# A change to a kernel

A Trainium2 kernel in raw Bass. Each change is traced through the code before it is run; then its result is given, and at the end why.

## The inputs

From the reference program:

~~~python
kernel_name = 'mk_cond_seq_d1_seqx_r2_1c7d14'
~~~

The reference program's inputs, by name, type and shape:

~~~text
x: float32 [4, 1024, 512]
cond_1024: float32 [4, 512]
L0_cond_Wm: float32 [512, 3072]
L0_cond_bm: float32 [3072]
L0_cond_Lam_re: float32 [128]
L0_cond_Lam_im: float32 [128]
L0_cond_B_re: float32 [128, 512]
L0_cond_B_im: float32 [128, 512]
L0_cond_C_re: float32 [512, 128]
L0_cond_C_im: float32 [512, 128]
L0_cond_D_diag: float32 [512]
L0_cond_log_step: float32 [128]
L0_cond_Wc: float32 [512, 1024]
L0_cond_bc: float32 [1024]
L0_cond_W1: float32 [512, 2048]
L0_cond_b1: float32 [2048]
L0_cond_W2: float32 [2048, 512]
L0_cond_b2: float32 [512]
~~~

## The kernel

This version passes the check below. Parts that the changes do not touch are left out, as marked.

~~~python
from contextlib import ExitStack
import numpy as np
import concourse.bass as bass
from concourse import mybir
F32 = mybir.dt.float32
F32R = mybir.dt.float32r
I32 = mybir.dt.int32
ALU = mybir.AluOpType
ACT = mybir.ActivationFunctionType
P = 128
BATCH, LEN, D = 4, 1024, 512
STATES = 128
TOK = 512
PER_SEQ = LEN // TOK
BLOCKS = BATCH * PER_SEQ
KD = D // P
HID = 4 * D
FT = HID // P
GROUP = 4
GROUPS = FT // GROUP
LAG = 2
EPS = 1e-5
MODS = 8
FIRST_MODS = 3
A1, S1, GA, GD, A2, S2, GB, G2 = (KD * i for i in range(8))
PARAMS = 8 * KD
SM_BIAS, SM_B1, SM_B2, SM_D, SM_RE, SM_IM, SM_STEP = 0, MODS * KD, MODS * KD + FT, MODS * KD + FT + KD, \
    MODS * KD + FT + 2 * KD, MODS * KD + FT + 2 * KD + 1, MODS * KD + FT + 2 * KD + 2
SMALLS = SM_STEP + 1
COARSE, FINE = TOK // 32, 32
ANGLES = COARSE + FINE
ROUND = 1.5 * 2.0 ** 23
# ... lines 33 to 37 left out
        part = float(np.ldexp(np.round(np.ldexp(m, b)), int(e) - b))
# ... lines 39 to 41 left out
LN2_PARTS = f32_parts(np.log(2.0), [12])
TWO_PI_PARTS = f32_parts(2 * np.pi, [10, 10])
EXP_TERMS = [1.0 / float(np.prod(np.arange(1, k + 1))) for k in range(9)]
SIN_TERMS = [(-1.0) ** k / float(np.prod(np.arange(1, 2 * k + 2))) for k in range(7)]
COS_TERMS = [(-1.0) ** k / float(np.prod(np.arange(1, 2 * k + 1))) for k in range(8)]
RSQRT_GUESS = 0x5F3759DF
def build(nc, x_in, cond_in, small_in, mod_in, b_in, c_in, w1_in, w2_in, out):
    with ExitStack() as ctx:
        def sb(name, shape, dt=F32):
            return ctx.enter_context(nc.sbuf_tensor(name, shape, dt))
        def raw(name, shape):
            with nc.sbuf_tensor(name, shape, F32) as t:
                return t
        def sem(name):
            return ctx.enter_context(nc.semaphore(name))
        w1_raw = raw("w1_raw", [P, GROUPS, KD, TOK])
        w1_lo = sb("w1_lo", [P, GROUPS, KD, TOK], F32R)
        w1_hi = sb("w1_hi", [P, GROUPS, KD, TOK], F32R)
        mod_w = raw("mod_w", [P, MODS, KD, D])
# ... lines 61 to 63 left out
        b_raw = raw("b_raw", [P, KD, 2, STATES])
        b_lo = sb("b_lo", [P, KD, 2, STATES], F32R)
        b_hi = sb("b_hi", [P, KD, 2, STATES], F32R)
        c_raw = raw("c_raw", [P, 2, D])
        c_lo = sb("c_lo", [P, 2, D], F32R)
        c_hi = sb("c_hi", [P, 2, D], F32R)
        y = sb("y", [P, 2, KD, TOK])
        t = sb("t", [P, KD, TOK])
        u2_hi = sb("u2_hi", [P, KD, TOK], F32R)
        u2_lo = sb("u2_lo", [P, KD, TOK], F32R)
        s_hi = sb("s_hi", [P, 2, TOK], F32R)
        s_lo = sb("s_lo", [P, 2, TOK], F32R)
        h_hi = sb("h_hi", [P, 2, TOK], F32R)
        h_lo = sb("h_lo", [P, 2, TOK], F32R)
        q = sb("q", [P, 2, TOK])
        r = sb("r", [P, TOK])
        small = sb("small", [P, SMALLS])
        cond = sb("cond", [P, KD, BATCH])
# ... lines 82 to 86 left out
        out_c, out_s = sb("out_c", [P, TOK]), sb("out_s", [P, TOK])
        in_c, in_s = sb("in_c", [P, TOK]), sb("in_s", [P, TOK])
        state = sb("state", [P, 2])
        col = sb("col", [P, 24])
        coli = sb("coli", [P, 1], I32)
        ramp_i = sb("ramp_i", [P, ANGLES], I32)
        ang = sb("ang", [P, 6, ANGLES])
        acc = [ctx.enter_context(nc.psum_tensor(f"acc{m}", [P, TOK], F32)) for m in range(KD)]
        hid = [ctx.enter_context(nc.psum_tensor(f"hid{m}", [P, TOK], F32)) for m in range(2)]
        aux = [ctx.enter_context(nc.psum_tensor(f"aux{m}", [P, TOK], F32)) for m in range(2)]
        mod_ps = acc[0]
        small_in_sem, cond_in_sem = sem("small_loaded"), sem("cond_loaded")
        mod_loaded = [sem(f"mod_loaded{c}") for c in range(MODS)]
        b_loaded, c_loaded = sem("b_loaded"), sem("c_loaded")
        w1_loaded = [sem(f"w1_loaded{g}") for g in range(GROUPS)]
        w2_loaded = [sem(f"w2_loaded{g}") for g in range(GROUPS)]
        x_loaded = [[sem(f"x_loaded{s}_{k}") for k in range(KD)] for s in range(2)]
        y_stored = [sem(f"y_stored{k}") for k in range(KD)]
        mean_w_set = sem("mean_w_set")
        mods_done = sem("mods_done")
        b_hi_done, c_hi_done, w1_hi_done, w2_hi_done = (sem(f"{n}_hi_done") for n in ("b", "c", "w1", "w2"))
        b_split, c_split, w1_split, w2_split = (sem(f"{n}_split") for n in ("b", "c", "w1", "w2"))
        table_step = sem("table_step")
        tables_pool = sem("tables_pool")
        table_dve = sem("table_dve")
        params_step = sem("params_step")
        half_sum = sem("half_sum")
# ... lines 114 to 139 left out
        NEWTON_FIRST, NEWTON = 1 + 3, 1 + 3 * 3
        ROT = 14
# ... lines 142 to 146 left out
            block(BLOCKS - 1, 1)
        is_last = lambda n: isinstance(n, int) and n == BLOCKS - 1
        is_first = lambda n: isinstance(n, int) and n == 0
        block = ctx.enter_context(nc.Block())
        @block.sync
        def _(sp):
            sp.dma_start(small[:], small_in).then_inc(small_in_sem, 16)
            sp.dma_start(cond[:], cond_in).then_inc(cond_in_sem, 16)
            def load_x(n, s):
                for k in range(KD):
                    if not (isinstance(n, int) and n < 2):
                        sp.wait_ge(y_stored[k], n * 16 - 16)
                    sp.dma_start(y[:, s, k, :], x_in[n, :, k, :]).then_inc(x_loaded[s][k], 16)
            def load_mod(c):
                sp.dma_start(mod_w[:, c], mod_in[c]).then_inc(mod_loaded[c], 16)
            load_x(0, 0)
            for c in range(FIRST_MODS):
                load_mod(c)
            sp.dma_start(b_raw[:], b_in).then_inc(b_loaded, 16)
            sp.dma_start(c_raw[:], c_in).then_inc(c_loaded, 16)
            for g in range(GROUPS):
                sp.dma_start(w1_raw[:, g], w1_in[g]).then_inc(w1_loaded[g], 16)
            for c in range(FIRST_MODS, MODS):
                load_mod(c)
            load_x(1, 1)
            for g in range(GROUPS):
                sp.wait_ge(mods_done, g + 1)
                sp.dma_start(w2_raw[:, g * GROUP:(g + 1) * GROUP], w2_in[:, g * GROUP:(g + 1) * GROUP])\
                    .then_inc(w2_loaded[g], 16)
            def io(n, s):
                for k in range(KD):
                    sp.wait_ge(y_out, n * KD + k + 1)
                    sp.dma_start(out[n, :, k, :], y[:, s, k, :]).then_inc(y_stored[k], 16)
            io(0, 0)
            load_x(2, 0)
            with sp.Fori(0, (BLOCKS - 4) // 2) as i:
                for j, s in ((1, 1), (2, 0)):
                    io(i * 2 + j, s)
                    load_x(i * 2 + j + 2, s)
            io(BLOCKS - 3, 1)
            load_x(BLOCKS - 1, 1)
            io(BLOCKS - 2, 0)
            io(BLOCKS - 1, 1)
            for k in range(KD):
                sp.wait_ge(y_stored[k], 16 * BLOCKS)
        @block.gpsimd
        def _(pool):
            nc.gpsimd.memset(mean_w[:], 1.0 / D).then_inc(mean_w_set, 1)
            steps = [0]
            def then(ins):
                steps[0] += 1
                ins.then_inc(table_step, 1)
                pool.wait_ge(table_step, steps[0])
            def ts(o, a, s1, s2, op0=ALU.mult, op1=ALU.add):
                then(nc.gpsimd.tensor_scalar(o, a, s1, s2, op0, op1))
            def tt(o, a, b, op):
                then(nc.gpsimd.tensor_tensor(o, a, b, op))
            c = lambda i: col[:, i:i + 1]
# ... lines 205 to 207 left out
            j = ang[:, 0]
            then(nc.gpsimd.tensor_copy(j, ramp_i[:]))
            pool.wait_ge(small_in_sem, 16)
            def exp(o, a, k, f, p):
                ts(p, a, -87.0, 88.0, ALU.max, ALU.min)
                ts(k, p, float(np.float32(1 / np.log(2.0))), ROUND)
                ts(k, k, ROUND, None, ALU.subtract, ALU.bypass)
                for part in LN2_PARTS:
                    ts(f, k, -part, None, ALU.mult, ALU.bypass)
                    tt(p, p, f, ALU.add)
                ts(f, p, EXP_TERMS[8], EXP_TERMS[7])
                for term in EXP_TERMS[6::-1]:
                    ts(f, f, p, term)
                ts(k, k, 127.0, 2.0 ** 23, ALU.add, ALU.mult)
                then(nc.gpsimd.tensor_copy(coli[:], k))
                tt(o, f, coli[:].bitcast(F32), ALU.mult)
            dt_c, r_c, th = c(0), c(1), c(2)
            exp(dt_c, step, c(3), c(4), c(5))
            tt(c(6), re, dt_c, ALU.mult)
            exp(r_c, c(6), c(3), c(4), c(5))
            tt(th, im, dt_c, ALU.mult)
            ts(c(3), th, float(np.float32(1 / (2 * np.pi))), ROUND)
            ts(c(3), c(3), ROUND, None, ALU.subtract, ALU.bypass)
# ... lines 231 to 244 left out
            ts(half, turns, float(np.float32(np.pi)), None, ALU.mult, ALU.bypass)
            w, sn, cs = ang[:, 2], ang[:, 3], ang[:, 4]
            tt(w, half, half, ALU.mult)
            for o, terms in ((sn, SIN_TERMS), (cs, COS_TERMS)):
                ts(o, w, terms[-1], terms[-2])
                for term in terms[-3::-1]:
                    tt(o, o, w, ALU.mult)
                    ts(o, o, term, None, ALU.add, ALU.bypass)
            tt(sn, sn, half, ALU.mult)
            tt(cs, cs, sn, ALU.mult)
            tt(sn, sn, sn, ALU.mult)
            ts(ang[:, 1], cs, 2.0, None, ALU.mult, ALU.bypass)
            ts(ang[:, 2], sn, -2.0, 1.0)
            tt(c(7), re, re, ALU.mult)
            tt(c(8), im, im, ALU.mult)
            tt(c(7), c(7), c(8), ALU.add)
            nc.gpsimd.memset(c(9), 0.0).then_inc(tables_pool, 1)
            for g in range(GROUPS):
                part = slice(g * GROUP, (g + 1) * GROUP)
                pool.wait_ge(w2_hi_done, g + 1)
                nc.gpsimd.tensor_tensor(w2_lo[:, part], w2_raw[:, part], w2_hi[:, part].bitcast(F32),
                                        ALU.subtract).then_inc(w2_split, 1)
        @block.tensor
        def _(pe):
            def product(dst, w_hi, w_lo, v_hi, v_lo, first, last):
                nc.tensor.matmul(dst, w_hi, v_hi, start=first, stop=False)
                nc.tensor.matmul(dst, w_hi, v_lo, start=False, stop=False)
                return nc.tensor.matmul(dst, w_lo, v_hi, start=False, stop=last)
            def modulation(c):
                pe.wait_ge(mod_loaded[c], 16)
                for kk in range(KD):
                    o = mod_ps[:, (c * KD + kk) * BATCH:(c * KD + kk + 1) * BATCH]
                    for k in range(KD):
                        last = nc.tensor.matmul(o, mod_w[:, c, k, kk * P:(kk + 1) * P], cond[:, k, :],
                                                start=(k == 0), stop=(k == KD - 1))
                last.then_inc(mods_done, 1)
            def mean(m, ln):
                pe.wait_ge(chunk_sum, m * 2 + ln + 1)
                nc.tensor.matmul(aux[0][:], mean_w[:], r[:], start=True, stop=True).then_inc(mean_ready, 1)
            def variance(m, ln):
                pe.wait_ge(square_sum, m * 2 + ln + 1)
                nc.tensor.matmul(aux[1][:], mean_w[:], r[:], start=True, stop=True).then_inc(var_ready, 1)
            def b_product(m, k):
                pe.wait_ge(u1_lo_done, m * KD + k + 1)
                for c in range(2):
                    last = product(aux[c][:], b_hi[:, k, c, :], b_lo[:, k, c, :], s_hi[:, k % 2, :],
                                   s_lo[:, k % 2, :], k == 0, k == KD - 1)
                last.then_inc(b_done, 1)
            def c_product(m, mm):
                if mm == 0:
                    pe.wait_ge(x_lo_done, m * 2 + 2)
                else:
                    if mm >= 2:
                        pe.wait_ge(y_mid, m * KD + mm - 1)
                for c in range(2):
                    part = slice(mm * P, (mm + 1) * P)
                    last = product(aux[mm % 2][:], c_hi[:, c, part], c_lo[:, c, part], s_hi[:, c, :],
                                   s_lo[:, c, :], c == 0, c == 1)
                last.then_inc(c_done, 1)
            def w1_product(n, f, half):
                if half == 0:
                    if not (is_first(n) and f < 2):
                        pe.wait_ge(h_lo_done, n * FT + f - 1)
                    if is_first(n) and f % GROUP == 0:
                        pe.wait_ge(w1_split, f // GROUP + 1)
                for k in range(half * KD // 2, (half + 1) * KD // 2):
                    if f == 0:
                        pe.wait_ge(u2_lo_done, n * KD + k + 1)
                    g, part = f // GROUP, slice(f % GROUP * P, (f % GROUP + 1) * P)
                    last = product(hid[f % 2][:], w1_hi[:, g, k, part], w1_lo[:, g, k, part], u2_hi[:, k, :],
                                   u2_lo[:, k, :], k == 0, k == KD - 1)
                if half == 1:
                    last.then_inc(w1_done, 1)
            def w2_product(n, f, half):
                if half == 0:
                    pe.wait_ge(h_lo_done, n * FT + f + 1)
                    if is_first(n) and f % GROUP == 0:
                        pe.wait_ge(w2_split, f // GROUP + 1)
                for m in range(half * KD // 2, (half + 1) * KD // 2):
                    if f == 0 and not is_first(n):
                        pe.wait_ge(y_out, n * KD - KD + m + 1)
                    part = slice(m * P, (m + 1) * P)
                    last = product(acc[m][:], w2_hi[:, f, part], w2_lo[:, f, part], h_hi[:, f % 2, :],
                                   h_lo[:, f % 2, :], f == 0, f == FT - 1)
                    if f == FT - 1:
                        last.then_inc(acc_done, 1)
                if half == 1 and f < FT - 1:
                    last.then_inc(w2_done, 1)
            pe.wait_ge(mean_w_set, 1)
            mean(0, 0)
            pe.wait_ge(cond_in_sem, 16)
            for c in range(FIRST_MODS):
                modulation(c)
            variance(0, 0)
            pe.wait_ge(b_split, 1)
            for k in range(KD):
                b_product(0, k)
            for c in range(FIRST_MODS, MODS):
                modulation(c)
            pe.wait_ge(c_split, 1)
            for mm in range(KD):
                c_product(0, mm)
            mean(0, 1)
            variance(0, 1)
            def front(m, f, quarter):
                at = (f, quarter)
                if at == (2, 3):
                    mean(m, 0)
# ... lines 353 to 388 left out
        def _(act):
            def copy(o, a):
                return nc.scalar.activation(o, a, ACT.Copy)
            def squares(m, ln):
                for k, o in enumerate((q[:, 0, :], q[:, 1, :], r[:], aux[1][:])):
                    act.wait_ge(centered, m * 2 * KD + ln * KD + k + 1)
                    nc.scalar.activation(o, t[:, k, :], ACT.Square).then_inc(squared, 1)
# ... lines 396 to 399 left out
            def s5_input(m, chunks):
                for k in chunks:
                    modulate(m, 0, k, A1, S1)
                    act.wait_ge(modulated, m * 2 * KD + k + 1)
                    if k >= 2:
                        act.wait_ge(b_done, m * KD + k - 1)
                    copy(s_hi[:, k % 2, :], t[:, k, :]).then_inc(u1_hi_done, 1)
            def states_hi(m, c):
                act.wait_ge(rot, m * ROT + (ROT - 1 if c == 0 else ROT))
                copy(s_hi[:, c, :], t[:, 2, :] if c == 0 else q[:, 0, :]).then_inc(x_hi_done, 1)
            def bias_y(m, s):
                for k in range(KD):
                    act.wait_ge(centered, m * 2 * KD + KD + k + 1)
                    nc.scalar.activation(y[:, s, k, :], y[:, s, k, :], ACT.Identity,
                                         bias=front_par[:, GB + k:GB + k + 1]).then_inc(y_biased, 1)
            def ff_input(m):
                for k in range(KD):
                    modulate(m, 1, k, A2, S2)
            def ff_input_hi(m):
                if not is_first(m):
                    act.wait_ge(w1_done, m * FT)
                for k in range(KD):
                    act.wait_ge(modulated, m * 2 * KD + KD + k + 1)
                    copy(u2_hi[:, k, :], t[:, k, :]).then_inc(u2_hi_done, 1)
            def gelu(n, f):
                act.wait_ge(w1_done, n * FT + f + 1)
                nc.scalar.activation(hid[f % 2][:], hid[f % 2][:], ACT.Gelu_apprx_tanh,
                                     bias=small[:, SM_B1 + f:SM_B1 + f + 1]).then_inc(gelu_done, 1)
            def hidden_hi(n, f):
                act.wait_ge(gelu_done, n * FT + f + 1)
                if f >= 2:
                    act.wait_ge(w2_done, n * (FT - 1) + f - 1)
                elif not is_first(n):
                    if f == 0:
                        act.wait_ge(w2_done, n * (FT - 1))
                    else:
                        act.wait_ge(acc_done, n * KD)
                copy(h_hi[:, f % 2, :], hid[f % 2][:]).then_inc(h_hi_done, 1)
            act.wait_ge(b_loaded, 16)
            copy(b_hi[:], b_raw[:]).then_inc(b_hi_done, 1)
            squares(0, 0)
            act.wait_ge(c_loaded, 16)
            copy(c_hi[:], c_raw[:]).then_inc(c_hi_done, 1)
            act.wait_ge(params_step, 3)
            s5_input(0, range(KD))
            for g in range(GROUPS):
                act.wait_ge(w1_loaded[g], 16)
                copy(w1_hi[:, g], w1_raw[:, g]).then_inc(w1_hi_done, 1)
            for c in range(2):
                states_hi(0, c)
            squares(0, 1)
            bias_y(0, 0)
            ff_input(0)
            ff_input_hi(0)
            act.wait_ge(mods_done, MODS)
            for g in range(GROUPS):
                part = slice(g * GROUP, (g + 1) * GROUP)
                act.wait_ge(w2_loaded[g], 16)
                copy(w2_hi[:, part], w2_raw[:, part]).then_inc(w2_hi_done, 1)
            def feed_forward(n, s):
                m = n + 1
# ... lines 461 to 484 left out
        def _(dve):
            def tt(o, a, b, op):
                return nc.vector.tensor_tensor(o, a, b, op)
            def add(o, a, b):
                return tt(o, a, b, ALU.add)
            def sub(o, a, b):
                return tt(o, a, b, ALU.subtract)
            def mul(o, a, b):
                return tt(o, a, b, ALU.mult)
            def low(o, whole, hi):
                return sub(o, whole, hi.bitcast(F32))
            def feature_sum(m, s, ln):
                for h in range(2):
                    if ln == 0:
                        for k in (2 * h, 2 * h + 1):
                            dve.wait_ge(x_loaded[s][k], (m - s) * 8 + 16)
                    else:
                        dve.wait_ge(y_mid, m * KD + 2 * h + 2)
                    add(q[:, h, :], y[:, s, 2 * h, :], y[:, s, 2 * h + 1, :]).then_inc(half_sum, 1)
                dve.wait_ge(half_sum, m * 4 + ln * 2 + 2)
                add(r[:], q[:, 0, :], q[:, 1, :]).then_inc(chunk_sum, 1)
            def center(m, s, ln):
                dve.wait_ge(mean_ready, m * 2 + ln + 1)
                for k in range(KD):
                    sub(t[:, k, :], y[:, s, k, :], aux[0][:]).then_inc(centered, 1)
                dve.wait_ge(squared, m * 2 * KD + ln * KD + 2)
                add(q[:, 0, :], q[:, 0, :], q[:, 1, :]).then_inc(square_pair, 1)
                dve.wait_ge(squared, m * 2 * KD + ln * KD + KD)
                add(r[:], r[:], aux[1][:]).then_inc(square_pair, 1)
                dve.wait_ge(square_pair, m * 4 + ln * 2 + 2)
                nc.vector.scalar_tensor_tensor(r[:], r[:], EPS * KD, q[:, 0, :], ALU.add, ALU.add)\
                    .then_inc(square_sum, 1)
            def rsqrt(m, ln, part):
                v, e = aux[1][:], q[:, 1, :]
                at = [m * 2 * NEWTON + ln * NEWTON + (0 if part == 0 else NEWTON_FIRST)]
                def then(ins):
                    at[0] = at[0] + 1
                    ins.then_inc(newton, 1)
                    dve.wait_ge(newton, at[0])
                if part == 0:
                    dve.wait_ge(var_ready, m * 2 + ln + 1)
                    then(nc.vector.tensor_scalar(r[:].bitcast(I32), v.bitcast(I32), -0.5, float(RSQRT_GUESS),
                                                 ALU.mult, ALU.add))
                for _ in range(1 if part == 0 else 2):
                    then(mul(e, r[:], r[:]))
                    then(nc.vector.scalar_tensor_tensor(e, e, -0.5, v, ALU.mult, ALU.mult))
                    then(nc.vector.scalar_tensor_tensor(r[:], e, 1.5, r[:], ALU.add, ALU.mult))
            def normalize(m, ln):
                for k in range(KD):
                    mul(t[:, k, :], t[:, k, :], r[:]).then_inc(normed, 1)
            def s5_input_lo(m, s, chunks):
                for k in chunks:
                    dve.wait_ge(u1_hi_done, m * KD + k + 1)
                    low(s_lo[:, k % 2, :], t[:, k, :], s_hi[:, k % 2, :]).then_inc(u1_lo_done, 1)
                    nc.vector.scalar_tensor_tensor(y[:, s, k, :], t[:, k, :], front_par[:, GD + k:GD + k + 1],
                                                   y[:, s, k, :], ALU.mult, ALU.add).then_inc(skip_added, 1)
            def rotate_in(m):
                dve.wait_ge(b_done, m * KD + KD)
                dve.wait_ge(skip_added, m * KD + KD)
                z = [t[:, k, :] for k in range(KD)]
                mul(z[0], in_c[:], aux[0][:]).then_inc(rot, 1)
                mul(z[2], in_s[:], aux[1][:]).then_inc(rot, 1)
                mul(z[1], in_c[:], aux[1][:]).then_inc(rot, 1)
                mul(z[3], in_s[:], aux[0][:]).then_inc(rot, 1)
                dve.wait_ge(rot, m * ROT + 2)
                sub(z[0], z[0], z[2]).then_inc(rot, 1)
                dve.wait_ge(rot, m * ROT + 4)
                add(z[1], z[1], z[3]).then_inc(rot, 1)
            def recur(m, starts):
                z = [t[:, k, :] for k in range(KD)]
                if not starts:
                    dve.wait_ge(carried, m * 2)
                for c in range(2):
                    dve.wait_ge(rot, m * ROT + 5 + c)
                    nc.vector.tensor_tensor_scan(z[c], col[:, 1:2].to_broadcast([P, TOK]), z[c],
                                                 0.0 if starts else state[:, c:c + 1],
                                                 ALU.mult, ALU.add).then_inc(rot, 1)
            def rotate_out(m):
# ... lines 563 to 581 left out
                dve.wait_ge(x_hi_done, m * 2 + 2)
                low(s_lo[:, 1, :], q[:, 0, :], s_hi[:, 1, :]).then_inc(x_lo_done, 1)
            def residual(m, s, k):
                dve.wait_ge(c_done, m * KD + k + 1)
                nc.vector.scalar_tensor_tensor(y[:, s, k, :], aux[k % 2][:], front_par[:, GA + k:GA + k + 1],
                                               y[:, s, k, :], ALU.mult, ALU.add).then_inc(y_mid, 1)
            def ff_input_lo(m):
                for k in range(KD):
                    dve.wait_ge(u2_hi_done, m * KD + k + 1)
                    low(u2_lo[:, k, :], t[:, k, :], u2_hi[:, k, :]).then_inc(u2_lo_done, 1)
            def hidden_lo(n, f):
                dve.wait_ge(h_hi_done, n * FT + f + 1)
                low(h_lo[:, f % 2, :], hid[f % 2][:], h_hi[:, f % 2, :]).then_inc(h_lo_done, 1)
            def output(n, s):
                for k in range(KD):
                    dve.wait_ge(acc_done, n * KD + k + 1)
                    dve.wait_ge(y_biased, n * KD + k + 1)
                    nc.vector.scalar_tensor_tensor(y[:, s, k, :], acc[k][:], gate_now[:, k:k + 1], y[:, s, k, :],
                                                   ALU.mult, ALU.add).then_inc(y_out, 1)
            def modulation(c, o, extra=0.0):
                ps = mod_ps[:, c * KD * BATCH:(c + 1) * KD * BATCH].rearrange("p (k b) -> p k b", b=BATCH)
                bias = small[:, SM_BIAS + c * KD:SM_BIAS + (c + 1) * KD].unsqueeze(2).to_broadcast([P, KD, BATCH])
                return nc.vector.scalar_tensor_tensor(o, ps, extra, bias, ALU.add, ALU.add)
            def wide(i):
                return small[:, i:i + KD].unsqueeze(2).to_broadcast([P, KD, BATCH])
            def par(i):
                return params[:, :, i:i + KD].rearrange("p b k -> p k b")
            feature_sum(0, 0, 0)
            center(0, 0, 0)
            dve.wait_ge(b_hi_done, 1)
            low(b_lo[:], b_raw[:], b_hi[:]).then_inc(b_split, 1)
            rsqrt(0, 0, 0)
            rsqrt(0, 0, 1)
            normalize(0, 0)
            dve.wait_ge(c_hi_done, 1)
            low(c_lo[:], c_raw[:], c_hi[:]).then_inc(c_split, 1)
            dve.wait_ge(mods_done, FIRST_MODS)
            modulation(0, par(S1))
            modulation(1, par(A1), 1.0)
            modulation(2, par(GA)).then_inc(params_step, 1)
            dve.wait_ge(params_step, 1)
            mul(par(GD), par(GA), wide(SM_D)).then_inc(params_step, 1)
            dve.wait_ge(params_step, 2)
            nc.vector.tensor_copy(front_par[:, 0:A2], params[:, 0, 0:A2]).then_inc(params_step, 1)
            dve.wait_ge(params_step, 3)
            s5_input_lo(0, 0, range(KD))
            dve.wait_ge(tables_pool, 1)
            def grid(i, coarse):
                if coarse:
                    return ang[:, i, 0:COARSE].unsqueeze(2).to_broadcast([P, COARSE, FINE])
                return ang[:, i, COARSE:ANGLES].unsqueeze(1).to_broadcast([P, COARSE, FINE])
            def as_grid(o):
                return o.rearrange("p (a b) -> p a b", b=FINE)
            steps = [0]
            def then(ins):
                steps[0] += 1
                ins.then_inc(table_dve, 1)
                dve.wait_ge(table_dve, steps[0])
            def c(i):
                return col[:, i:i + 1]
            mul(as_grid(out_c[:]), grid(2, True), grid(2, False)).then_inc(table_dve, 1)
            mul(as_grid(in_c[:]), grid(1, True), grid(1, False)).then_inc(table_dve, 1)
            mul(as_grid(out_s[:]), grid(1, True), grid(2, False)).then_inc(table_dve, 1)
            mul(as_grid(in_s[:]), grid(2, True), grid(1, False)).then_inc(table_dve, 1)
            steps[0] = 4
            dve.wait_ge(table_dve, 4)
            then(sub(out_c[:], out_c[:], in_c[:]))
            then(add(out_s[:], out_s[:], in_s[:]))
            re, im = small[:, SM_RE:SM_RE + 1], small[:, SM_IM:SM_IM + 1]
            then(nc.vector.reciprocal(c(10), c(7)))
            then(nc.vector.tensor_scalar(c(11), out_c[:, 0:1], c(1), 1.0, ALU.mult, ALU.subtract))
            then(mul(c(12), out_s[:, 0:1], c(1)))
            then(mul(c(13), c(12), im))
            then(nc.vector.scalar_tensor_tensor(c(13), c(11), re, c(13), ALU.mult, ALU.add))
            then(mul(c(14), c(11), im))
            then(nc.vector.scalar_tensor_tensor(c(14), c(12), re, c(14), ALU.mult, ALU.subtract))
            then(nc.vector.tensor_scalar(c(15), c(13), c(10), 2.0, ALU.mult, ALU.mult))
            then(nc.vector.tensor_scalar(c(16), c(14), c(10), 2.0, ALU.mult, ALU.mult))
            then(nc.vector.tensor_scalar(in_c[:], out_s[:], c(16), None, ALU.mult))
            then(nc.vector.scalar_tensor_tensor(in_c[:], out_c[:], c(15), in_c[:], ALU.mult, ALU.add))
            then(nc.vector.tensor_scalar(in_s[:], out_s[:], c(15), None, ALU.mult))
            then(nc.vector.scalar_tensor_tensor(in_s[:], out_c[:], c(16), in_s[:], ALU.mult, ALU.subtract))
            rotate_in(0)
            recur(0, True)
            rotate_out(0)
            for k in range(KD):
                residual(0, 0, k)
            feature_sum(0, 0, 1)
            for g in range(GROUPS):
                dve.wait_ge(w1_hi_done, g + 1)
                low(w1_lo[:, g], w1_raw[:, g], w1_hi[:, g]).then_inc(w1_split, 1)
            dve.wait_ge(mods_done, MODS)
            f1, s0, sh = (scratch[:, i] for i in range(3))
            modulation(4, f1, 1.0)
            modulation(6, par(A2), 1.0)
            modulation(7, s0)
            modulation(3, sh)
            modulation(5, par(G2)).then_inc(params_step, 1)
            dve.wait_ge(params_step, 4)
            mul(par(A2), par(A2), f1)
            mul(s0, s0, f1)
            mul(par(GB), par(G2), wide(SM_B2)).then_inc(params_step, 1)
            dve.wait_ge(params_step, 5)
            add(par(S2), s0, sh).then_inc(params_step, 1)
            dve.wait_ge(params_step, 6)
            nc.vector.tensor_copy(front_par[:, A2:PARAMS], params[:, 0, A2:PARAMS])
            nc.vector.tensor_copy(gate_now[:], params[:, 0, G2:G2 + KD]).then_inc(params_step, 1)
            center(0, 0, 1)
            rsqrt(0, 1, 0)
            rsqrt(0, 1, 1)
            normalize(0, 1)
            ff_input_lo(0)
            def feed_forward(n, s):
# ... lines 695 to 734 left out
            def load_params(m, seq):
                nc.vector.tensor_copy(front_par[:], params[:, bass.ds(seq_of[0], 1), :].rearrange("p o c -> p (o c)"))\
                    .then_inc(params_step, 1)
            seq_of = [None]
            feed_forward(0, 0)
            with dve.Fori(0, (BLOCKS - 2) // 2) as i:
# ... lines 741 to 743 left out
                nc.vector.tensor_copy(gate_now[:], params[:, bass.ds(i + 1, 1), G2:G2 + KD]
                                      .rearrange("p o c -> p (o c)")).then_inc(params_step, 1)
                dve.wait_ge(params_step, i * 2 + 9)
                feed_forward(i * 2 + 2, 0)
            feed_forward(BLOCKS - 1, 1)
def kernel(x, cond_1024, L0_cond_Wm, L0_cond_bm, L0_cond_Lam_re, L0_cond_Lam_im, L0_cond_B_re, L0_cond_B_im,
# ... lines 750 to 752 left out
    from concourse.bass_utils import run_bass_kernel_spmd as _run
    def rows(a, last):
        return np.asarray(a).reshape(-1, P, last).transpose(1, 0, 2)
    def cols(a):
        return np.asarray(a).reshape(-1, P).T
    x_blocks = np.asarray(x).reshape(BATCH, PER_SEQ, TOK, KD, P).transpose(0, 1, 4, 3, 2)
    wm = np.asarray(L0_cond_Wm).reshape(KD, P, 6, D).transpose(2, 1, 0, 3)
    wc = np.asarray(L0_cond_Wc).reshape(KD, P, 2, D).transpose(2, 1, 0, 3)
    arrays = {
        "h_x": x_blocks.reshape(BLOCKS, P, KD, TOK),
        "h_cond": rows(np.asarray(cond_1024).T, BATCH),
        "h_small": np.concatenate([cols(L0_cond_bm), cols(L0_cond_bc), cols(L0_cond_b1), cols(L0_cond_b2),
                                    cols(L0_cond_D_diag), cols(L0_cond_Lam_re), cols(L0_cond_Lam_im),
                                    cols(L0_cond_log_step)], axis=1),
        "h_mod": np.concatenate([wm, wc], axis=0),
        "h_b": np.stack([rows(np.asarray(L0_cond_B_re).T, P), rows(np.asarray(L0_cond_B_im).T, P)], axis=2),
        "h_c": np.stack([np.asarray(L0_cond_C_re).T, np.asarray(L0_cond_C_im).T], axis=1),
# ... lines 770 to 774 left out
    args = [nc.dram_tensor(k, a.shape, F32, kind="ExternalInput").ap() for k, a in arrays.items()]
    out = nc.dram_tensor("out_y", (BLOCKS, P, KD, TOK), F32, kind="ExternalOutput").ap()
# ... lines 777 to 781 left out
~~~

## The check

Each version is built for the chip and then run in the instruction-level simulator with its race detector on. The run must end, and the outputs must be finite and agree with the reference within bounds. A version can fail by a data race, a semaphore race, a deadlock, NaN or inf, wrong values, a read of memory that it has not written, or a refusal by the build. The simulator fills memory that was never written with NaN and refuses most reads of bytes that still belong to an earlier tile.

## Change 1, to the kernel above

~~~diff
--- before.py
+++ after.py
@@ -21,12 +21,14 @@
 LAG = 2
 EPS = 1e-5
 MODS = 8
+MOD_ORDER = (1, 0, 2, 3, 4, 5, 6, 7)
 FIRST_MODS = 3
 A1, S1, GA, GD, A2, S2, GB, G2 = (KD * i for i in range(8))
 PARAMS = 8 * KD
 SM_BIAS, SM_B1, SM_B2, SM_D, SM_RE, SM_IM, SM_STEP = 0, MODS * KD, MODS * KD + FT, MODS * KD + FT + KD, \
     MODS * KD + FT + 2 * KD, MODS * KD + FT + 2 * KD + 1, MODS * KD + FT + 2 * KD + 2
-SMALLS = SM_STEP + 1
+SM_UNIT = SM_STEP + 1
+SMALLS = SM_UNIT + BATCH
 COARSE, FINE = TOK // 32, 32
 ANGLES = COARSE + FINE
 ROUND = 1.5 * 2.0 ** 23
@@ -69,10 +71,12 @@
         c_hi = sb("c_hi", [P, 2, D], F32R)
         y = sb("y", [P, 2, KD, TOK])
         t = sb("t", [P, KD, TOK])
+        mod_rows = raw("mod_rows", [P, MODS, D])
         u2_hi = sb("u2_hi", [P, KD, TOK], F32R)
         u2_lo = sb("u2_lo", [P, KD, TOK], F32R)
         s_hi = sb("s_hi", [P, 2, TOK], F32R)
         s_lo = sb("s_lo", [P, 2, TOK], F32R)
+        table_tmp = raw("table_tmp", [P, TOK])
         h_hi = sb("h_hi", [P, 2, TOK], F32R)
         h_lo = sb("h_lo", [P, 2, TOK], F32R)
         q = sb("q", [P, 2, TOK])
@@ -94,7 +98,7 @@
         acc = [ctx.enter_context(nc.psum_tensor(f"acc{m}", [P, TOK], F32)) for m in range(KD)]
         hid = [ctx.enter_context(nc.psum_tensor(f"hid{m}", [P, TOK], F32)) for m in range(2)]
         aux = [ctx.enter_context(nc.psum_tensor(f"aux{m}", [P, TOK], F32)) for m in range(2)]
-        mod_ps = acc[0]
+        mod_ps = hid[1]
         small_in_sem, cond_in_sem = sem("small_loaded"), sem("cond_loaded")
         mod_loaded = [sem(f"mod_loaded{c}") for c in range(MODS)]
         b_loaded, c_loaded = sem("b_loaded"), sem("c_loaded")
@@ -103,11 +107,15 @@
         x_loaded = [[sem(f"x_loaded{s}_{k}") for k in range(KD)] for s in range(2)]
         y_stored = [sem(f"y_stored{k}") for k in range(KD)]
         mean_w_set = sem("mean_w_set")
+        mod_product = sem("mod_product")
+        mod_copied = sem("mod_copied")
         mods_done = sem("mods_done")
         b_hi_done, c_hi_done, w1_hi_done, w2_hi_done = (sem(f"{n}_hi_done") for n in ("b", "c", "w1", "w2"))
         b_split, c_split, w1_split, w2_split = (sem(f"{n}_split") for n in ("b", "c", "w1", "w2"))
         table_step = sem("table_step")
-        tables_pool = sem("tables_pool")
+        dt_ready = sem("dt_ready")
+        radius_ready = sem("radius_ready")
+        tables_ready = sem("tables_ready")
         table_dve = sem("table_dve")
         params_step = sem("params_step")
         half_sum = sem("half_sum")
@@ -147,6 +155,21 @@
             block(BLOCKS - 1, 1)
         is_last = lambda n: isinstance(n, int) and n == BLOCKS - 1
         is_first = lambda n: isinstance(n, int) and n == 0
+        def exponential(engine, then, o, a, k, f, p):
+            def ts(o, a, s1, s2, op0=ALU.mult, op1=ALU.add):
+                then(engine.tensor_scalar(o, a, s1, s2, op0, op1))
+            ts(p, a, -87.0, 88.0, ALU.max, ALU.min)
+            ts(k, p, float(np.float32(1 / np.log(2.0))), ROUND)
+            ts(k, k, ROUND, None, ALU.subtract, ALU.bypass)
+            for part in LN2_PARTS:
+                ts(f, k, -part, None, ALU.mult, ALU.bypass)
+                then(engine.tensor_tensor(p, p, f, ALU.add))
+            ts(f, p, EXP_TERMS[8], EXP_TERMS[7])
+            for term in EXP_TERMS[6::-1]:
+                ts(f, f, p, term)
+            ts(k, k, 127.0, 2.0 ** 23, ALU.add, ALU.mult)
+            then(engine.tensor_copy(coli[:], k))
+            then(engine.tensor_tensor(o, f, coli[:].bitcast(F32), ALU.mult))
         block = ctx.enter_context(nc.Block())
         @block.sync
         def _(sp):
@@ -159,18 +182,25 @@
                     sp.dma_start(y[:, s, k, :], x_in[n, :, k, :]).then_inc(x_loaded[s][k], 16)
             def load_mod(c):
                 sp.dma_start(mod_w[:, c], mod_in[c]).then_inc(mod_loaded[c], 16)
+            def load_w1(g):
+                sp.dma_start(w1_raw[:, g], w1_in[g]).then_inc(w1_loaded[g], 16)
             load_x(0, 0)
-            for c in range(FIRST_MODS):
+            for c in MOD_ORDER[:2]:
                 load_mod(c)
             sp.dma_start(b_raw[:], b_in).then_inc(b_loaded, 16)
+            for c in MOD_ORDER[2:4]:
+                load_mod(c)
             sp.dma_start(c_raw[:], c_in).then_inc(c_loaded, 16)
+            load_mod(MOD_ORDER[4])
+            load_w1(0)
+            for c in MOD_ORDER[5:]:
+                load_mod(c)
+            load_w1(1)
+            load_x(1, 1)
+            for g in range(2, GROUPS):
+                load_w1(g)
             for g in range(GROUPS):
-                sp.dma_start(w1_raw[:, g], w1_in[g]).then_inc(w1_loaded[g], 16)
-            for c in range(FIRST_MODS, MODS):
-                load_mod(c)
-            load_x(1, 1)
-            for g in range(GROUPS):
-                sp.wait_ge(mods_done, g + 1)
+                sp.wait_ge(mod_product, MOD_ORDER.index(g) + 1)
                 sp.dma_start(w2_raw[:, g * GROUP:(g + 1) * GROUP], w2_in[:, g * GROUP:(g + 1) * GROUP])\
                     .then_inc(w2_loaded[g], 16)
             def io(n, s):
@@ -208,23 +238,9 @@
             j = ang[:, 0]
             then(nc.gpsimd.tensor_copy(j, ramp_i[:]))
             pool.wait_ge(small_in_sem, 16)
-            def exp(o, a, k, f, p):
-                ts(p, a, -87.0, 88.0, ALU.max, ALU.min)
-                ts(k, p, float(np.float32(1 / np.log(2.0))), ROUND)
-                ts(k, k, ROUND, None, ALU.subtract, ALU.bypass)
-                for part in LN2_PARTS:
-                    ts(f, k, -part, None, ALU.mult, ALU.bypass)
-                    tt(p, p, f, ALU.add)
-                ts(f, p, EXP_TERMS[8], EXP_TERMS[7])
-                for term in EXP_TERMS[6::-1]:
-                    ts(f, f, p, term)
-                ts(k, k, 127.0, 2.0 ** 23, ALU.add, ALU.mult)
-                then(nc.gpsimd.tensor_copy(coli[:], k))
-                tt(o, f, coli[:].bitcast(F32), ALU.mult)
             dt_c, r_c, th = c(0), c(1), c(2)
-            exp(dt_c, step, c(3), c(4), c(5))
-            tt(c(6), re, dt_c, ALU.mult)
-            exp(r_c, c(6), c(3), c(4), c(5))
+            exponential(nc.gpsimd, then, dt_c, step, c(3), c(4), c(5))
+            nc.gpsimd.memset(c(9), 0.0).then_inc(dt_ready, 1)
             tt(th, im, dt_c, ALU.mult)
             ts(c(3), th, float(np.float32(1 / (2 * np.pi))), ROUND)
             ts(c(3), c(3), ROUND, None, ALU.subtract, ALU.bypass)
@@ -245,20 +261,64 @@
             ts(half, turns, float(np.float32(np.pi)), None, ALU.mult, ALU.bypass)
             w, sn, cs = ang[:, 2], ang[:, 3], ang[:, 4]
             tt(w, half, half, ALU.mult)
-            for o, terms in ((sn, SIN_TERMS), (cs, COS_TERMS)):
-                ts(o, w, terms[-1], terms[-2])
-                for term in terms[-3::-1]:
-                    tt(o, o, w, ALU.mult)
-                    ts(o, o, term, None, ALU.add, ALU.bypass)
+            def step_of(ins):
+                steps[0] += 1
+                ins.then_inc(table_step, 1)
+                pool.wait_ge(table_step, steps[0] - 1)
+            step_of(nc.gpsimd.tensor_scalar(cs, w, COS_TERMS[-1], COS_TERMS[-2], ALU.mult, ALU.add))
+            step_of(nc.gpsimd.tensor_scalar(sn, w, SIN_TERMS[-1], SIN_TERMS[-2], ALU.mult, ALU.add))
+            for i in range(len(COS_TERMS) - 2):
+                step_of(nc.gpsimd.tensor_tensor(cs, cs, w, ALU.mult))
+                if i < len(SIN_TERMS) - 2:
+                    step_of(nc.gpsimd.tensor_tensor(sn, sn, w, ALU.mult))
+                step_of(nc.gpsimd.tensor_scalar(cs, cs, COS_TERMS[-3 - i], None, ALU.add, ALU.bypass))
+                if i < len(SIN_TERMS) - 2:
+                    step_of(nc.gpsimd.tensor_scalar(sn, sn, SIN_TERMS[-3 - i], None, ALU.add, ALU.bypass))
+                else:
+                    pool.wait_ge(table_step, steps[0])
             tt(sn, sn, half, ALU.mult)
             tt(cs, cs, sn, ALU.mult)
             tt(sn, sn, sn, ALU.mult)
             ts(ang[:, 1], cs, 2.0, None, ALU.mult, ALU.bypass)
             ts(ang[:, 2], sn, -2.0, 1.0)
-            tt(c(7), re, re, ALU.mult)
-            tt(c(8), im, im, ALU.mult)
-            tt(c(7), c(7), c(8), ALU.add)
-            nc.gpsimd.memset(c(9), 0.0).then_inc(tables_pool, 1)
+            def grid(i, coarse):
+                if coarse:
+                    return ang[:, i, 0:COARSE].unsqueeze(2).to_broadcast([P, COARSE, FINE])
+                return ang[:, i, COARSE:ANGLES].unsqueeze(1).to_broadcast([P, COARSE, FINE])
+            def as_grid(o):
+                return o.rearrange("p (a b) -> p a b", b=FINE)
+            def side(o, a, b, op):
+                steps[0] += 1
+                nc.gpsimd.tensor_tensor(o, a, b, op).then_inc(table_step, 1)
+            side(as_grid(out_c[:]), grid(2, True), grid(2, False), ALU.mult)
+            side(as_grid(in_c[:]), grid(1, True), grid(1, False), ALU.mult)
+            side(as_grid(out_s[:]), grid(1, True), grid(2, False), ALU.mult)
+            tt(as_grid(in_s[:]), grid(2, True), grid(1, False), ALU.mult)
+            side(out_c[:], out_c[:], in_c[:], ALU.subtract)
+            tt(out_s[:], out_s[:], in_s[:], ALU.add)
+            pool.wait_ge(radius_ready, 1)
+            ts(c(11), out_c[:, 0:1], r_c, 1.0, ALU.mult, ALU.subtract)
+            tt(c(12), out_s[:, 0:1], r_c, ALU.mult)
+            side(c(13), c(11), re, ALU.mult)
+            side(c(14), c(12), im, ALU.mult)
+            side(c(15), c(12), re, ALU.mult)
+            tt(c(16), c(11), im, ALU.mult)
+            side(c(13), c(13), c(14), ALU.add)
+            tt(c(15), c(15), c(16), ALU.subtract)
+            ts(c(17), c(13), c(10), 2.0, ALU.mult, ALU.mult)
+            ts(c(18), c(15), c(10), 2.0, ALU.mult, ALU.mult)
+            ts(in_c[:], out_c[:], c(17), None, ALU.mult, ALU.bypass)
+            ts(in_s[:], out_s[:], c(18), None, ALU.mult, ALU.bypass)
+            tt(in_c[:], in_c[:], in_s[:], ALU.add)
+            ts(in_s[:], out_s[:], c(17), None, ALU.mult, ALU.bypass)
+            ts(table_tmp[:], out_c[:], c(18), None, ALU.mult, ALU.bypass)
+            nc.gpsimd.tensor_tensor(in_s[:], in_s[:], table_tmp[:], ALU.subtract).then_inc(tables_ready, 1)
+            pool.wait_ge(c_hi_done, 1)
+            nc.gpsimd.tensor_tensor(c_lo[:], c_raw[:], c_hi[:].bitcast(F32), ALU.subtract).then_inc(c_split, 1)
+            for g in range(GROUPS):
+                pool.wait_ge(w1_hi_done, g + 1)
+                nc.gpsimd.tensor_tensor(w1_lo[:, g], w1_raw[:, g], w1_hi[:, g].bitcast(F32),
+                                        ALU.subtract).then_inc(w1_split, 1)
             for g in range(GROUPS):
                 part = slice(g * GROUP, (g + 1) * GROUP)
                 pool.wait_ge(w2_hi_done, g + 1)
@@ -270,13 +330,22 @@
                 nc.tensor.matmul(dst, w_hi, v_hi, start=first, stop=False)
                 nc.tensor.matmul(dst, w_hi, v_lo, start=False, stop=False)
                 return nc.tensor.matmul(dst, w_lo, v_hi, start=False, stop=last)
-            def modulation(c):
+            def modulation(i):
+                c = MOD_ORDER[i]
+                if i >= KD:
+                    pe.wait_ge(mod_copied, i - KD + 1)
                 pe.wait_ge(mod_loaded[c], 16)
+                for k in range(KD):
+                    last = nc.tensor.matmul(acc[i % KD][0:BATCH, :], cond[:, k, :], mod_w[:, c, k, :],
+                                            start=(k == 0), stop=(k == KD - 1))
+                last.then_inc(mod_product, 1)
+            def turn(i):
+                c = MOD_ORDER[i]
+                pe.wait_ge(mod_copied, i + 1)
                 for kk in range(KD):
-                    o = mod_ps[:, (c * KD + kk) * BATCH:(c * KD + kk + 1) * BATCH]
-                    for k in range(KD):
-                        last = nc.tensor.matmul(o, mod_w[:, c, k, kk * P:(kk + 1) * P], cond[:, k, :],
-                                                start=(k == 0), stop=(k == KD - 1))
+                    last = nc.tensor.matmul(mod_ps[:, (c * KD + kk) * BATCH:(c * KD + kk + 1) * BATCH],
+                                            mod_rows[0:BATCH, c, kk * P:(kk + 1) * P],
+                                            small[0:BATCH, SM_UNIT:SM_UNIT + BATCH], start=True, stop=True)
                 last.then_inc(mods_done, 1)
             def mean(m, ln):
                 pe.wait_ge(chunk_sum, m * 2 + ln + 1)
@@ -333,19 +402,31 @@
             pe.wait_ge(mean_w_set, 1)
             mean(0, 0)
             pe.wait_ge(cond_in_sem, 16)
-            for c in range(FIRST_MODS):
-                modulation(c)
+            modulation(0)
             variance(0, 0)
+            modulation(1)
+            pe.wait_ge(small_in_sem, 16)
+            turn(0)
+            modulation(2)
+            turn(1)
+            modulation(3)
+            turn(2)
             pe.wait_ge(b_split, 1)
             for k in range(KD):
                 b_product(0, k)
-            for c in range(FIRST_MODS, MODS):
-                modulation(c)
+            turn(3)
+            modulation(4)
+            modulation(5)
+            turn(4)
             pe.wait_ge(c_split, 1)
             for mm in range(KD):
                 c_product(0, mm)
+            modulation(6)
             mean(0, 1)
+            modulation(7)
             variance(0, 1)
+            for i in (5, 6, 7):
+                turn(i)
             def front(m, f, quarter):
                 at = (f, quarter)
                 if at == (2, 3):
@@ -435,23 +516,38 @@
                     else:
                         act.wait_ge(acc_done, n * KD)
                 copy(h_hi[:, f % 2, :], hid[f % 2][:]).then_inc(h_hi_done, 1)
+            def mod_row(i):
+                act.wait_ge(mod_product, i + 1)
+                copy(mod_rows[0:BATCH, MOD_ORDER[i], :], acc[i % KD][0:BATCH, :]).then_inc(mod_copied, 1)
+            def w1_part(g):
+                act.wait_ge(w1_loaded[g], 16)
+                copy(w1_hi[:, g], w1_raw[:, g]).then_inc(w1_hi_done, 1)
+            squares(0, 0)
             act.wait_ge(b_loaded, 16)
             copy(b_hi[:], b_raw[:]).then_inc(b_hi_done, 1)
-            squares(0, 0)
+            mod_row(0)
+            mod_row(1)
+            mod_row(2)
+            act.wait_ge(params_step, 3)
+            s5_input(0, range(KD))
             act.wait_ge(c_loaded, 16)
             copy(c_hi[:], c_raw[:]).then_inc(c_hi_done, 1)
-            act.wait_ge(params_step, 3)
-            s5_input(0, range(KD))
-            for g in range(GROUPS):
-                act.wait_ge(w1_loaded[g], 16)
-                copy(w1_hi[:, g], w1_raw[:, g]).then_inc(w1_hi_done, 1)
+            mod_row(3)
+            w1_part(0)
+            mod_row(4)
+            mod_row(5)
+            w1_part(1)
             for c in range(2):
                 states_hi(0, c)
+            w1_part(2)
+            mod_row(6)
             squares(0, 1)
+            mod_row(7)
             bias_y(0, 0)
+            w1_part(3)
             ff_input(0)
             ff_input_hi(0)
-            act.wait_ge(mods_done, MODS)
+            act.wait_ge(mod_product, MODS)
             for g in range(GROUPS):
                 part = slice(g * GROUP, (g + 1) * GROUP)
                 act.wait_ge(w2_loaded[g], 16)
@@ -606,15 +702,27 @@
                 return small[:, i:i + KD].unsqueeze(2).to_broadcast([P, KD, BATCH])
             def par(i):
                 return params[:, :, i:i + KD].rearrange("p b k -> p k b")
+            steps = [0]
+            def then(ins):
+                steps[0] += 1
+                ins.then_inc(table_dve, 1)
+                dve.wait_ge(table_dve, steps[0])
+            def c(i):
+                return col[:, i:i + 1]
+            re, im = small[:, SM_RE:SM_RE + 1], small[:, SM_IM:SM_IM + 1]
+            dve.wait_ge(small_in_sem, 16)
+            then(mul(c(7), re, re))
+            then(mul(c(8), im, im))
+            then(add(c(7), c(7), c(8)))
+            then(nc.vector.reciprocal(c(10), c(7)))
             feature_sum(0, 0, 0)
             center(0, 0, 0)
-            dve.wait_ge(b_hi_done, 1)
-            low(b_lo[:], b_raw[:], b_hi[:]).then_inc(b_split, 1)
+            dve.wait_ge(dt_ready, 1)
+            then(mul(c(6), re, c(0)))
+            exponential(nc.vector, then, c(1), c(6), c(19), c(20), c(21))
+            nc.vector.memset(c(22), 0.0).then_inc(radius_ready, 1)
             rsqrt(0, 0, 0)
             rsqrt(0, 0, 1)
-            normalize(0, 0)
-            dve.wait_ge(c_hi_done, 1)
-            low(c_lo[:], c_raw[:], c_hi[:]).then_inc(c_split, 1)
             dve.wait_ge(mods_done, FIRST_MODS)
             modulation(0, par(S1))
             modulation(1, par(A1), 1.0)
@@ -624,52 +732,20 @@
             dve.wait_ge(params_step, 2)
             nc.vector.tensor_copy(front_par[:, 0:A2], params[:, 0, 0:A2]).then_inc(params_step, 1)
             dve.wait_ge(params_step, 3)
+            normalize(0, 0)
+            dve.wait_ge(b_hi_done, 1)
+            low(b_lo[:], b_raw[:], b_hi[:]).then_inc(b_split, 1)
             s5_input_lo(0, 0, range(KD))
-            dve.wait_ge(tables_pool, 1)
-            def grid(i, coarse):
-                if coarse:
-                    return ang[:, i, 0:COARSE].unsqueeze(2).to_broadcast([P, COARSE, FINE])
-                return ang[:, i, COARSE:ANGLES].unsqueeze(1).to_broadcast([P, COARSE, FINE])
-            def as_grid(o):
-                return o.rearrange("p (a b) -> p a b", b=FINE)
-            steps = [0]
-            def then(ins):
-                steps[0] += 1
-                ins.then_inc(table_dve, 1)
-                dve.wait_ge(table_dve, steps[0])
-            def c(i):
-                return col[:, i:i + 1]
-            mul(as_grid(out_c[:]), grid(2, True), grid(2, False)).then_inc(table_dve, 1)
-            mul(as_grid(in_c[:]), grid(1, True), grid(1, False)).then_inc(table_dve, 1)
-            mul(as_grid(out_s[:]), grid(1, True), grid(2, False)).then_inc(table_dve, 1)
-            mul(as_grid(in_s[:]), grid(2, True), grid(1, False)).then_inc(table_dve, 1)
-            steps[0] = 4
-            dve.wait_ge(table_dve, 4)
-            then(sub(out_c[:], out_c[:], in_c[:]))
-            then(add(out_s[:], out_s[:], in_s[:]))
-            re, im = small[:, SM_RE:SM_RE + 1], small[:, SM_IM:SM_IM + 1]
-            then(nc.vector.reciprocal(c(10), c(7)))
-            then(nc.vector.tensor_scalar(c(11), out_c[:, 0:1], c(1), 1.0, ALU.mult, ALU.subtract))
-            then(mul(c(12), out_s[:, 0:1], c(1)))
-            then(mul(c(13), c(12), im))
-            then(nc.vector.scalar_tensor_tensor(c(13), c(11), re, c(13), ALU.mult, ALU.add))
-            then(mul(c(14), c(11), im))
-            then(nc.vector.scalar_tensor_tensor(c(14), c(12), re, c(14), ALU.mult, ALU.subtract))
-            then(nc.vector.tensor_scalar(c(15), c(13), c(10), 2.0, ALU.mult, ALU.mult))
-            then(nc.vector.tensor_scalar(c(16), c(14), c(10), 2.0, ALU.mult, ALU.mult))
-            then(nc.vector.tensor_scalar(in_c[:], out_s[:], c(16), None, ALU.mult))
-            then(nc.vector.scalar_tensor_tensor(in_c[:], out_c[:], c(15), in_c[:], ALU.mult, ALU.add))
-            then(nc.vector.tensor_scalar(in_s[:], out_s[:], c(15), None, ALU.mult))
-            then(nc.vector.scalar_tensor_tensor(in_s[:], out_c[:], c(16), in_s[:], ALU.mult, ALU.subtract))
+            dve.wait_ge(tables_ready, 1)
             rotate_in(0)
             recur(0, True)
             rotate_out(0)
             for k in range(KD):
                 residual(0, 0, k)
             feature_sum(0, 0, 1)
-            for g in range(GROUPS):
-                dve.wait_ge(w1_hi_done, g + 1)
-                low(w1_lo[:, g], w1_raw[:, g], w1_hi[:, g]).then_inc(w1_split, 1)
+            center(0, 0, 1)
+            rsqrt(0, 1, 0)
+            rsqrt(0, 1, 1)
             dve.wait_ge(mods_done, MODS)
             f1, s0, sh = (scratch[:, i] for i in range(3))
             modulation(4, f1, 1.0)
@@ -686,9 +762,6 @@
             dve.wait_ge(params_step, 6)
             nc.vector.tensor_copy(front_par[:, A2:PARAMS], params[:, 0, A2:PARAMS])
             nc.vector.tensor_copy(gate_now[:], params[:, 0, G2:G2 + KD]).then_inc(params_step, 1)
-            center(0, 0, 1)
-            rsqrt(0, 1, 0)
-            rsqrt(0, 1, 1)
             normalize(0, 1)
             ff_input_lo(0)
             def feed_forward(n, s):
@@ -763,7 +836,7 @@
         "h_cond": rows(np.asarray(cond_1024).T, BATCH),
         "h_small": np.concatenate([cols(L0_cond_bm), cols(L0_cond_bc), cols(L0_cond_b1), cols(L0_cond_b2),
                                     cols(L0_cond_D_diag), cols(L0_cond_Lam_re), cols(L0_cond_Lam_im),
-                                    cols(L0_cond_log_step)], axis=1),
+                                    cols(L0_cond_log_step), np.eye(P, BATCH, dtype=np.float32)], axis=1),
         "h_mod": np.concatenate([wm, wc], axis=0),
         "h_b": np.stack([rows(np.asarray(L0_cond_B_re).T, P), rows(np.asarray(L0_cond_B_im).T, P)], axis=2),
         "h_c": np.stack([np.asarray(L0_cond_C_re).T, np.asarray(L0_cond_C_im).T], axis=1),
~~~

### Trace

1. The hunks in order.
   - Constants: `MOD_ORDER = (1, 0, 2, 3, 4, 5, 6, 7)`, `SM_UNIT`, and `SMALLS` grows by 4.
   - Buffers: `mod_rows` [P, 8, 512] and `table_tmp` [P, 512], both through `raw`; `mod_ps` moves from `acc[0]` to `hid[1]`.
   - Semaphores: `mod_product`, `mod_copied`, `dt_ready`, `radius_ready` and `tables_ready` are new; `tables_pool` goes.
   - `exponential` becomes shared by two engines and uses `coli`.
   - sync: loads reordered; the w2 loads wait on `mod_product`.
   - gpsimd: one exp left, interleaved sine and cosine chains, grid tables, then c and w1 splits.
   - tensor: modulation into `acc[i % KD][0:BATCH]`, then `turn` into `mod_ps`.
   - scalar: `mod_row` copies, w1 parts spread out.
   - vector: radius exp early, `normalize(0, 0)` after the parameters, `center(0, 0, 1)` and rsqrt before the second half of the parameters.
   - host: an identity block appended to `h_small`.

2. Aliases. `raw` frees its tensor at once, so later tensors take its bytes. `mod_rows` is 8*512*4 = 16384 bytes and `u2_hi` plus `u2_lo` are 8192 each, so it covers exactly those two. Is `u2_hi` written while a `turn` still reads `mod_rows`? `ff_input_hi(0)` waits `modulated`, whose source is the `normalize(0, 1)` result, and the vector engine issues that after `dve.wait_ge(mods_done, MODS)`. All turns are done by then (the body of `modulate` is not shown). `table_tmp`, 2048 bytes, lies on the first half of `h_hi`; that is first written after `w1_done`, downstream of `tables_ready`. Both aliases hold.

3. Modulation products. The output [4, 512] fp32 fills one bank; the stationary operand is `cond[:, k, :]` [128, 4] and the moving one is [128, 512]. For i = 4 the wait is `mod_copied >= 1`, so `acc[0]` has been copied; i = 7 waits 4, so `acc[3]` has been copied. `turn(0)` uses c = 1, reads row block 1 after `mod_copied >= 1`, and multiplies by the 4 by 4 identity in `small`, after `small_in_sem`. The orientation is right: out[p, b] = rows[b, p]. Each turn group is a single matmul with `start=True`. The Trainium skill (PSUM page) says this clears bits and not data, so earlier columns of `hid[1]` survive.

4. Bank use of `hid[1]`. The vector engine reads it after `mods_done >= 3`. Can `turn(3)` write the bank meanwhile? `turn(3)` follows four `b_product` calls that wait `u1_lo_done`, which comes after the vector modulation reads through `params_step`. Ordered. Turns 4 to 7 precede the second read, which waits 8.

5. Deadlock check.
   - The scalar engine runs squares, b_hi, and mod rows 0, 1, 2. The tensor engine reaches `turn(2)` with only those, and the vector engine then passes `mods_done >= 3`.
   - `turn(3)` needs `mod_copied` 4, from `mod_row(3)` after `s5_input`, which needs `b_done` from products already issued.
   - `turn(4)` needs 5, from `mod_row(4)`, which needs product 5, issued before it.
   - `squares(0, 1)` needs mean(0, 1), issued before `modulation(7)`. `mod_row(7)` then feeds `turn(7)`.
   No cycle appears. The w2 loads wait `MOD_ORDER.index(g) + 1`, that is 2, 1, 3, 4 for g = 0..3, matching when slice g has been consumed.

6. Radius path. `c(0)` is complete before the `dt_ready` memset. The vector engine then reuses `coli` and columns 19 to 21, with every step waited. Is `c(10)` ready for the Pool read? It is written under `then` before `radius_ready`. Columns 7 and 8 are now written by the vector engine early; whether gpsimd uses them in the left-out table lines cannot be seen.

7. The interleaved chains. `step_of` increments `table_step` and then waits only `steps[0] - 1`, so one instruction may be outstanding. `len(COS_TERMS) - 2` = 6 and `len(SIN_TERMS) - 2` = 5. Let S be the count before an iteration.
   - i = 0: cs mult is S+1, then wait S; sn mult is S+2, then wait S+1; cs add is S+3 and reads the cs of S+1, already waited; sn add is S+4, issued after wait S+2. Sound.
   - i = 3 is the same.
   - i = 5 has no sine work. `step_of(nc.gpsimd.tensor_tensor(cs, cs, w, ALU.mult))` is S+1 and is followed by a wait for S only. The next Pool instruction is `step_of(nc.gpsimd.tensor_scalar(cs, cs, COS_TERMS[-3 - i], ...))`, which reads and rewrites the cs just being produced.
   Is there a wait in between? The `else` branch `pool.wait_ge(table_step, steps[0])` sits after the add, so it closes the add and not the multiply.

8. Does anything else order that pair? The Trainium skill's GPSIMD page says completion gates only what waits on the semaphore and does not hold back the next Pool instruction. It calls a cross-core read the case seen stale; here each core reads its own partitions, so the value may come out right. The dependence still has no completion wait, whereas every other dependent Pool pair here has one. A race detector that orders by semaphores has a read after write and a write after write on `ang[:, 4]` with nothing between.

9. The later Pool `side` calls: `out_c`, `in_c` and `out_s` products are all closed by `tt` waiting the full count. `side(out_c...)` followed by `tt(out_s...)` touch disjoint data. `side(c(13))` and `tt(c(15))` read finished columns. These hold.

10. `bias_y` and the moved `center`. The scalar line is `act.wait_ge(centered, m * 2 * KD + KD + k + 1)` and then an activation with `bias=front_par[:, GB + k:GB + k + 1]`. GB = 24. The first copy fills only `front_par[:, 0:A2]`, columns 0 to 15. Columns 16 and up come from `nc.vector.tensor_copy(front_par[:, A2:PARAMS], ...)`. Before the change `center(0, 0, 1)` stood after that copy, so `centered >= 5` implied it had been issued. Now `center(0, 0, 1)` precedes it, together with both rsqrt parts and the wait on `mods_done` 8.

11. Does any other scalar wait cover it? Before `bias_y(0, 0)` come `squares(0, 1)` (centered) and `mod_row(7)` (`mod_product` 8). The only scalar `params_step` wait printed before it is for 3. The copy needs `turn(7)`, which itself waits on `mod_row(7)`; after that come five vector modulations and more. So `bias_y` runs well ahead of the copy, reads unwritten columns 24 to 27, and the later copy is unordered with that read. This is a second fault: an access pair that nothing orders, and a read of memory that it has not written.

12. Weighing. Two faults stand. The Pool multiply and add at i = 5 has no wait between them on any schedule and comes early, during table building. The `front_par` read is an access pair that nothing orders, and it also reads memory that was not written. Both are unordered accesses to the same SBUF bytes, so a data race is the forecast, with an unwritten read from step 11 as the alternative if the detector passes same-core Pool pairs.

Verdict before the run: it fails with a data race (chance of passing: 4 in 100).

### Result

The version failed with a data race.

~~~text
RaceCondition: Single-core race (core 0)
READ(ang) without proper synchronization with prior op WRITE(ang) which is Pool instruction #72, but this READ is only synchronized with Pool instructions through #71.
Prior Instruction I-410 :  PL TensorTensor wait:S[table_step]>=63 out=[dt.float32@ang_set+192:[[288, 128], [1, 48]]] in=[dt.float32@ang_set+192:[[288, 128], [1, 48]], dt.float32@ang_set+96:[[288, 128], [1, 48]]] op=AluOpType.mult  update:S[table_step]++1
Current Instruction I-412 :  PL TensorScalarPtr wait:S[table_step]>=64 out=[dt.float32@ang_set+192:[[288, 128], [1, 48]]] in=[dt.float32@ang_set+192:[[288, 128], [1, 48]], 1] op0=AluOpType.add reverse0=False op1=AluOpType.bypass reverse1=False apply_transpose=False is_tensor_scalar_addr=False is_scalar_tensor_tensor=False is_tensor_tensor_scan=False negate_second_output=False  update:S[table_step]++1
~~~

## Trying a fix

Step 7: I-410's multiply makes `table_step` 65 at i = 5, but I-412's add waits 64; an `else` before it must wait the full count. Steps 10 and 11: `bias_y(0, 0)` needs `params_step` 7. Untraced: Pool's final subtraction reverses `out_c*c(18) - out_s*c(17)`, flipping `in_s`; swap its operands.

~~~diff
--- before.py
+++ after.py
@@ -272,4 +272,6 @@
                 if i < len(SIN_TERMS) - 2:
                     step_of(nc.gpsimd.tensor_tensor(sn, sn, w, ALU.mult))
+                else:
+                    pool.wait_ge(table_step, steps[0])
                 step_of(nc.gpsimd.tensor_scalar(cs, cs, COS_TERMS[-3 - i], None, ALU.add, ALU.bypass))
                 if i < len(SIN_TERMS) - 2:
@@ -313,5 +315,5 @@
             ts(in_s[:], out_s[:], c(17), None, ALU.mult, ALU.bypass)
             ts(table_tmp[:], out_c[:], c(18), None, ALU.mult, ALU.bypass)
-            nc.gpsimd.tensor_tensor(in_s[:], in_s[:], table_tmp[:], ALU.subtract).then_inc(tables_ready, 1)
+            nc.gpsimd.tensor_tensor(in_s[:], table_tmp[:], in_s[:], ALU.subtract).then_inc(tables_ready, 1)
             pool.wait_ge(c_hi_done, 1)
             nc.gpsimd.tensor_tensor(c_lo[:], c_raw[:], c_hi[:].bitcast(F32), ALU.subtract).then_inc(c_split, 1)
@@ -544,4 +546,5 @@
             squares(0, 1)
             mod_row(7)
+            act.wait_ge(params_step, 7)
             bias_y(0, 0)
             w1_part(3)
~~~

The new Pool wait closes the only unpaired multiply. Count 7 follows the `front_par` copy, and its producers need `squares(0, 1)` and `mod_row(7)`, both issued before the new scalar wait, so no cycle forms. The swapped subtraction restores the old sign. The remaining risk is in left-out lines: Pool may use columns 6 to 8 or `coli` there while the vector engine writes them, and the aliases rest on placement that is not fully printed. Chance of passing: 77 in 100.

The patched version passed the check.

The run confirms that the three hunks pass together, not on a chip; no run tested one alone. The patch cures the faults: both waits supply missing order, and the swap restores the sign. Sine and cosine still alternate. `bias_y(0, 0)` needs the scalar wait, because it reads what the parameter work writes; the wait also holds back `w1_part(3)`, which could stand before it, since it needs only `w1_loaded[3]`.

## Why change 1 failed

The race message gives the rule: a read must be synchronised with the prior write, even on one engine. Before the change each multiply and add went through `tt` and `ts`, whose `then` waited for the full count.

Across engines, a wait covers only what was issued before the increment that it counts, so moving the counted instruction ahead of the copy removes the cover.

Chip harm is unclear. The GPSIMD page reports stale reads when a different core wrote the bytes. It does not follow that a core's read of its own partitions is safe without a wait.

The trace in hindsight. The forecast was right, and step 7 decided it.

Steps 10 and 11 hold on order. The patched version adds the scalar wait that they call for; the unwritten read was not run alone. Step 9 checked order only and missed the sign of `in_s`; the wrong values of that fault were not run either.

Step 2 leaned on the unseen `modulate`, step 5 did not trace the unseen `w2_raw` layout, and step 6 left columns 7 and 8 open. The pass of the patched version shows no conflict on any of them under the check.

To carry over. When two dependent chains are interleaved so that each wait may lag by one instruction, compare the chain lengths and trace the trips where only the longer chain runs. When arithmetic moves to another engine, also rederive the operand order of each subtract.
